# A change to a kernel

A Trainium2 kernel in raw Bass. Each change is traced through the code before it is run; then its result is given, and at the end why.

## The inputs

From the reference program:

~~~python
kernel_name = 'mk_flamingo_gated_d2_seqx_r8_4b876e'
~~~

The reference program's inputs, by name, type and shape:

~~~text
x: float32 [16, 128, 128]
ctx_1024: float32 [16, 77, 128]
g_xattn: float32 [2]
g_ffn: float32 [2]
L0_xattn_W: float32 [128, 128]
L0_xattn_b: float32 [128]
L0_ffn_input_ids: int32 [2, 64]
L0_ffn_gate_w: float32 [16, 128]
L0_ffn_gate_b: float32 [16]
L0_ffn_w13: float32 [16, 128, 128]
L0_ffn_w2: float32 [16, 128, 64]
L0_ffn_w13_s: float32 [128, 128]
L0_ffn_w2_s: float32 [128, 64]
L1_xattn_Wq: float32 [128, 128]
L1_xattn_bq: float32 [128]
L1_xattn_Wk: float32 [128, 128]
L1_xattn_bk: float32 [128]
L1_xattn_Wv: float32 [128, 128]
L1_xattn_bv: float32 [128]
L1_xattn_Wo: float32 [128, 128]
L1_xattn_bo: float32 [128]
L1_ffn_router_w: float32 [8, 128]
L1_ffn_up_proj: float32 [8, 128, 256]
L1_ffn_down_proj: float32 [8, 128, 128]
~~~

## The kernel

This version passes the check below. Parts that the changes do not touch are left out, as marked.

~~~python
from contextlib import ExitStack
import concourse.bass as bass
from concourse import mybir
F32 = mybir.dt.float32
F32R = mybir.dt.float32r
ALU = mybir.AluOpType
ACT = mybir.ActivationFunctionType
AX = mybir.AxisListType.X
P = 128
NB = 16
S = 77
GB = 4
NG = NB // GB
GT = GB * P
GS = GB * S
NH, HD = 16, 8
HG = 4
NHG = NH // HG
HK = NH * S
# ... lines 20 to 36 stand in the diff
def chunk_col(c):
# ... lines 38 to 43 stand in the diff
        k = 0
        while k < S:
            at = h % UH * S + k
            n = min(S - k, P - at % P)
            out.append((h, h // UH * CU + at // P, at % P, k, n))
            k += n
    return out
class Moe:
    def __init__(self, name, phase, experts, topk, units, shared, scale, x_base, lo_base, route_base):
        self.name, self.phase, self.E, self.K = name, phase, experts, topk
# ... lines 54 to 60 stand in the diff
            size = 4
            for n in shape[1:]:
                size *= n
            if offset is None:
                offset = at[0]
                at[0] += -(-size // 32) * 32
            place[name] = offset
            return nc.alloc_sbuf_tensor_at(name, shape, dt, offset=offset)
        place = {}
        def psum(name, shape=(P, 512)):
            return stack.enter_context(nc.psum_tensor(name, list(shape), F32))
        def sem(name):
            return stack.enter_context(nc.semaphore(name))
        X = sb("X", [P, NB * P])
        xh = sb("xh", [P, 2 * GT], F32R)
        xl = sb("xl", [P, 2 * GT], F32R)
# ... lines 77 to 84 stand in the diff
        UPL = sb("UPL", [P, 8 * 2 * P], F32R)
# ... lines 86 to 89 left out
        PX = sb("PX", [P, 2, HK], F32, place["sg"])
        kr = sb("kr", [P, NHG, NB * S])
        CN = sb("CN", [P, NB, P])
        upraw = sb("upraw", [P, 8 * 2 * P])
# ... lines 94 to 101 stand in the diff
        RQ = sb("RQ", [P, NHG, 5, 32], F32R, None)
        CB = sb("CB", [P, 4 * P + 28])
        I, B0 = CB[:, 0:P], CB[:, P:2 * P]
# ... lines 105 to 110 left out
        WXo = sb("WXo", [P, P])
        WQH = sb("WQH", [P, P], F32R)
        WQL = sb("WQL", [P, P], F32R)
        W0 = sb("W0", [P, P])
# ... lines 115 to 119 left out
        PA = sb("PA", [P, GS], F32, place["sg"] + 3 * 1280)
        ptA = sb("ptA", [S, GT], F32, place["sg"] + 4 * 1280)
        qf = sb("qf", [P, GT], F32, place["W2T"])
# ... lines 123 to 131 stand in the diff
        mhalf = sb("mhalf", [P, GB])
# ... lines 133 to 138 left out
        cmx = sb("cmx", [P, NHG, HG])
# ... lines 140 to 149 left out
        rsm = sb("rsm", [P, 2, GB])
# ... lines 151 to 160 stand in the diff
        in_id, in_ctx, in_small, in_w, in_w0, in_gw = map(sem, (
            "in_id", "in_ctx", "in_small", "in_w", "in_w0", "in_gw"))
# ... lines 163 to 169 stand in the diff
        su_mm, su_a = sem("su_mm"), sem("su_a")
        stats, aggr, var_rdy, rstd_rdy, xn_rdy, xnT, xh_rdy, xl_rdy, x_done = map(sem, (
            "stats", "aggr", "var_rdy", "rstd_rdy", "xn_rdy", "xnT", "xh_rdy", "xl_rdy", "x_done"))
        a_sc, a_max, a_exp, a_ptr, a_ptc, a_sum, a_rec, a_r, a_pv = map(sem, (
            "a_sc", "a_max", "a_exp", "a_ptr", "a_ptc", "a_sum", "a_rec", "a_r", "a_pv"))
        v_mm, v_done, k_mm, k_f, k_h, k_l, rk_mm, kr_done, ks_done = map(sem, (
            "v_mm", "v_done", "k_mm", "k_f", "k_h", "k_l", "rk_mm", "kr_done", "ks_done"))
        route = {n: sem("route_" + n) for n in (
            "mm", "add", "act", "tanh", "pair", "z", "score", "vals", "top", "keep", "rep", "msk", "w", "sum", "rec",
            "comb", "tr", "rdy")}
        rows_out = sem("rows_out")
# ... lines 181 to 189 stand in the diff
        stored = sem("stored")
        mB = Moe("B", 1, 16, 4, 8, 1, 2.5, 4, 0, 0)
        mD = Moe("D", 3, 8, 2, 8, 0, 1.0, 8, 8, 4)
        for m in (mB, mD):
            m.g_done, m.u_done = sem(m.name + "_gate"), sem(m.name + "_up")
            m.dn, m.y_cp, m.y_tr = sem(m.name + "_down"), sem(m.name + "_y_copied"), sem(m.name + "_y_turned")
            m.s_done, m.t2 = sem(m.name + "_silu"), sem(m.name + "_gated")
            m.h_done = sem(m.name + "_hidden")
        mB.wh, mB.wl, mB.wd, mB.vals, mB.rep, mB.keep = WBH, WBL, W2T, valsB, repB, keepB
        mD.wh, mD.wl, mD.wd, mD.vals, mD.rep, mD.keep = UPH, UPL, downw, valsD, repD, keepD
        mB.gcol, mB.ucol = (lambda k: k * P), (lambda k: (8 + k) * P)
        mD.gcol, mD.ucol = (lambda k: 2 * k * P), (lambda k: (2 * k + 1) * P)
        mB.gw, mD.gw = 0, 32
        mB.per, mD.per = 2, 1
        mB.ring_in0, mD.ring_in0 = 0, 16 * mB.per * NG * mB.units // RING
        mB.tg, mD.tg = 2, 3
        passed = {e: sem(f"passed_{n}") for e, n in (
            (nc.vector, "dve"), (nc.tensor, "pe"), (nc.gpsimd, "pool"))}
        def wait_apart(eng, semaphore, value):
            eng.wait_ge(semaphore, value)
            eng.sem_inc(passed[eng], 1)
# ... lines 211 to 214 left out
        pieces = value_pieces()
        block = stack.enter_context(nc.Block())
        @block.sync
        def _(sp):
# ... lines 219 to 221 left out
            for g in range(NG):
                sp.dma_start(cT[:, g * GS:(g + 1) * GS], ctxT[:, g * GS:(g + 1) * GS]).then_inc(in_ct[g], 16)
            for g in range(1, NG):
                load_x(g)
            sp.dma_start(w13raw[:], w13).then_inc(in_w13, 16)
            sp.dma_start(W2T[:], w2).then_inc(in_w2, 16)
            sp.wait_ge(vs_zero, 1)
            sp.wait_ge(v_done, NG)
            for h, c, row, key, n in pieces:
# ... lines 231 to 244 stand in the diff
                at = comb_rows[m.route_base + g]
                for t in range(GB):
                    sp.dma_start(at[0:m.E, t * P:(t + 1) * P], ct[32 * t:32 * t + m.E, :]).then_inc(rows_out, 16)
                sp.wait_ge(rows_out, 16 * GB * (m.route_base + g + 1))
                for k in range(m.units):
                    if m.units * g + k >= RING:
                        sp.wait_ge(m.h_done, START + m.units * g + k - RING + 1)
# ... lines 252 to 264 left out
            for g in range(NG):
                sp.wait_ge(x_done, START + mD.x_base + g + 1)
                sp.dma_start(out[:, g * GT:(g + 1) * GT], X[:, g * GT:(g + 1) * GT]).then_inc(stored, 16)
            sp.wait_ge(stored, 16 * NG)
        @block.gpsimd
        def _(pool):
# ... lines 271 to 273 left out
            nc.gpsimd.memset(keepB[:], LOW)
# ... lines 275 to 280 stand in the diff
                pool.wait_ge(var_rdy, n)
# ... lines 282 to 288 stand in the diff
                                        ALU.mult).then_inc(ks_done, 1)
            def split_w13(n):
                part = slice(n * GT, min(17 * P, (n + 1) * GT))
# ... lines 292 to 321 left out
            def add_bo(g):
                wait_apart(pool, xn_rdy, 2 * NG + g + 1)
                xg = X[:, bass.ds(g * GT, GT)].rearrange("p (b d) -> p b d", b=GB)
                nc.gpsimd.tensor_tensor(xg, xg, tgbo.unsqueeze(1).to_broadcast([P, GB, P]),
                                        ALU.add).then_inc(bo_add, 1)
            def norm_apply(n, g):
                wait_apart(pool, xnT, n - 1)
                rows = [xn[:].rearrange("p (b d) -> p b d", b=GB),
                        X[:, bass.ds(g * GT, GT)].rearrange("p (b d) -> p b d", b=GB)]
                nc.gpsimd.tensor_tensor(rows[0], rows[1], mv[:, :, 0:1].to_broadcast([P, GB, P]),
                                        ALU.subtract).then_inc(centred, 1)
# ... lines 333 to 357 stand in the diff
                        inv_std(2 * NG + 3 + g)
                        norm_apply(2 * NG + 3 + g, (g + 2) % NG)
            pool.wait_ge(d_set, 1)
            pool.wait_ge(kr_done, START + NG * NHG)
# ... lines 362 to 370 stand in the diff
                split_up(n)
# ... lines 372 to 378 left out
                inv_std(3 * NG + g + 2)
# ... lines 380 to 386 stand in the diff
                mm(bank[g][:, 0:GS], W0[:], cT[:, g * GS:(g + 1) * GS], start=True, stop=True).then_inc(su_mm, 1)
# ... lines 388 to 398 left out
            def a_scores(g):
                pe.wait_ge(xh_rdy, g + 1)
                mm(Ybank[:, bass.ds(slot(g), GS)], B0, cT[:, bass.ds(g * GS, GS)], start=True, stop=False,
                   skip_group_check=True)
# ... lines 403 to 461 left out
            def m_gate(m, g, k):
                split3(Gb[k % 2][:], (m.wh, m.wl), m.gcol(k), slot(g), m.g_done)
# ... lines 464 to 478 left out
            def shared_down(g):
                pe.wait_ge(w2s_lo, 1)
                wait_apart(pe, sh_lo, g + 1)
                for n in range(2):
                    mm(Ybank[:, bass.ds(slot(g), GT)], W2S[:, n, :], hst[:], start=False, stop=False,
                       skip_group_check=True)
# ... lines 485 to 490 left out
            def m_logits(m, g):
                pe.wait_ge(gw_hi, 2)
                pe.wait_ge(xl_rdy, m.lo_base + g + 1)
                for t in range(GB):
                    at, own = slot(g) + t * P, 2 * m.E * t
                    mm(Tb[:, own:own + 2 * m.E], xh[:, at:at + P], GW[:, m.gw:m.gw + 2 * m.E], start=True, stop=False)
                    i = mm(Tb[:, own:own + m.E], xl[:, at:at + P], GW[:, m.gw:m.gw + m.E], start=False, stop=True)
                i.then_inc(route["mm"], 1)
            def m_route_T(m, g):
                pe.wait_ge(route["comb"], m.route_base + g + 1)
                tr(Tb[:, 0:P], comb[:].rearrange("p t e -> p (t e)"), I).then_inc(route["tr"], 1)
# ... lines 502 to 542 left out
            pe.wait_ge(kr_done, START + NG * NHG)
            m_up(m, 0, 0, ring=False)
            m_up(m, 0, 1, ring=False)
            pe.wait_ge(x_done, START + NG)
# ... lines 547 to 553 stand in the diff
                pe.wait_ge(xl_rdy, NG + g + 1)
                for n, (wp, xp) in enumerate(((WQH, xh), (WQH, xl), (WQL, xh))):
                    i = mm(Tb[:], wp[:], xp[:, bass.ds(slot(g), GT)], start=n == 0, stop=n == 2)
                i.then_inc(q_mm, 1)
            def c_repeat(g, s):
                if s == 0:
                    pe.wait_ge(q_l, g + 1)
                pe.wait_ge(qs_done, NHG * g + s)
                mm(Tb[:], RQ[:, s, 1:5, :].rearrange("p a b -> p (a b)"), qh[:], start=True, stop=False)
                mm(Tb[:], RQ[:, s, 0:4, :].rearrange("p a b -> p (a b)"), ql[:],
                   start=False, stop=True).then_inc(qs_mm, 1)
            def c_repeat_first(s):
                if s == 0:
                    pe.wait_ge(q_l, 1)
                if s >= 2:
                    pe.wait_ge(qs_done, s - 1)
# ... lines 570 to 664 stand in the diff
                if k == 5:
                    pe.wait_ge(x_done, START + 2 * NG - 1)
                    c_repeat_first(0)
                    c_repeat_first(1)
                if k >= 6:
# ... lines 670 to 686 stand in the diff
            for g in range(1, NG - 1):
                m_body(m, g, (3 * NG + g + 2, m, g + 1))
            m_body(m, NG - 1, None)
            m_turn(m, NG - 1, Eb)
# ... lines 691 to 697 stand in the diff
            act.dma_start(CB[:, 2 * P:], consts[:, 2 * P:]).then_inc(in_small, 16)
            act.dma_start(W4[:], w4).then_inc(in_w, 16)
            act.dma_start(CN[0:S, :, :], ctx).then_inc(in_ctx, 16)
            act.dma_start(graw[:], gate_router).then_inc(in_gw, 16)
            def score_weights(g):
                act.wait_ge(su_mm, g + 1)
                A(MT[:, g * GS:(g + 1) * GS], bank[g][:, 0:GS], ACT.Copy).then_inc(su_a, 1)
            act.wait_ge(in_small, 16)
            A(tg, tg, ACT.Tanh).then_inc(tg_rdy, 1)
            A(cols[:, 1:2], cols[:, 1:2], ACT.Copy, scale=QSCALE).then_inc(tg_rdy, 1)
# ... lines 708 to 719 left out
            def a_exps(g):
                act.wait_ge(a_max, g + 1)
                act.wait_ge(a_ptr, START + g)
                for t in range(GB):
                    i = A(PA[:, t * S:(t + 1) * S], Ybank[:, bass.ds(slot(g) + t * S, S)], ACT.Exp,
                          bias=amax[:, t:t + 1])
# ... lines 726 to 758 left out
            def m_route_tanh(m, g):
                if m is mD:
                    act.wait_ge(route["z"], g + 1)
                    A(score[:, :, 0:8], lgt[:, :, 0:8], ACT.Tanh, scale=0.5).then_inc(route["tanh"], 1)
# ... lines 763 to 809 left out
            def c_query(g, to=qf):
                act.wait_ge(q_mm, g + 1)
                if to is qf:
                    act.wait_ge(q_l, g)
                A(to[:], Tb[:], ACT.Identity, bias=cols[:, 1:2], scale=QSCALE).then_inc(q_f, 1)
# ... lines 815 to 867 stand in the diff
                if k == 4:
                    c_query(0, qf0)
                if k == 6:
                    c_repeat(0, 0, bR0[0])
                    c_repeat(0, 1, bR0[1])
                if k == 7:
                    c_repeat(0, 2, bR0[0])
# ... lines 875 to 889 stand in the diff
                m_body(m, g, (3 * NG + g + 2, m, g + 1))
            m_body(m, NG - 1, None)
            m_y_copy(m, NG - 1)
# ... lines 893 to 899 stand in the diff
            heads = I.rearrange("p (s r) -> p s r", s=NHG)
            for n in (2, 3):
                V.tensor_copy(RK[:, :, n, :], heads)
            V.tensor_copy(RQ[:, :, 1, :], heads)
            V.tensor_copy(RQ[:, :, 3, :], heads).then_inc(d_set, 1)
            def xt(g, t):
                return X[:, bass.ds(g * GT + t * P, P)]
# ... lines 907 to 924 left out
            def norm_lo(n, g):
                dve.wait_ge(xh_rdy, n)
                V.tensor_tensor(xl[:, bass.ds(slot(g), GT)], Tb[:], xh[:, bass.ds(slot(g), GT)].bitcast(F32),
# ... lines 928 to 934 stand in the diff
            dve.wait_ge(in_x[0], 16)
# ... lines 936 to 979 left out
                    V.tensor_reduce(lgt[:], lg, AX, ALU.add).then_inc(route["add"], 1)
# ... lines 981 to 1010 left out
            def route_weights(m, g):
                n = m.route_base + g + 1
                E = m.E
                dve.wait_ge(route["rep"], n)
                V.tensor_tensor(comb[:, :, 0:E], m.rep[:, :, 0:E], m.vals[:, :, 0:E], ALU.is_lt).then_inc(route["msk"], 1)
                if m is mD:
                    dve.wait_ge(route["tanh"], g + 1)
                    V.tensor_scalar(score[:, :, 0:E], score[:, :, 0:E], 0.5, 0.5, ALU.mult,
                                    ALU.add).then_inc(route["score"], 1)
                    dve.wait_ge(route["msk"], n)
                    dve.wait_ge(route["score"], n)
                    V.tensor_tensor(comb[:, :, 0:E], comb[:, :, 0:E], score[:, :, 0:E], ALU.mult).then_inc(route["comb"], 1)
                    return
                dve.wait_ge(route["msk"], n)
                V.tensor_tensor(comb[:, :, 0:E], comb[:, :, 0:E], score[:, :, 0:E], ALU.mult).then_inc(route["w"], 1)
                dve.wait_ge(route["w"], n)
                V.reduce_sum(rsm[:, 0, :], comb[:, :, 0:E], AX).then_inc(route["sum"], 1)
                dve.wait_ge(route["sum"], n)
                V.reciprocal(rsm[:, 1, :], rsm[:, 0, :]).then_inc(route["rec"], 1)
                dve.wait_ge(route["rec"], n)
                V.scalar_tensor_tensor(out=comb[:, :, 0:E], in0=comb[:, :, 0:E], scalar=m.scale,
                                       in1=rsm[:, 1, :].unsqueeze(2).to_broadcast([P, GB, E]),
                                       op0=ALU.mult, op1=ALU.mult).then_inc(route["comb"], 1)
# ... lines 1034 to 1043 left out
            def m_update(m, g, src):
                dve.wait_ge(m.y_tr, START + g + 1)
                xg = X[:, bass.ds(g * GT, GT)]
                V.tensor_tensor(xg, src[:], xg, ALU.add).then_inc(x_done, 1)
# ... lines 1048 to 1118 left out
            def c_split_high(g, whole=qf, high=qh):
                dve.wait_ge(q_f, g + 1)
                dve.wait_ge(qs_mm, NHG * g)
                V.tensor_copy(high[:], whole[:]).then_inc(q_h, 1)
# ... lines 1123 to 1186 stand in the diff
                    if t == 2 and last:
# ... lines 1188 to 1209 stand in the diff
            c_body(NG - 1, False, True)
# ... lines 1211 to 1217 stand in the diff
            for g in range(NG - 1):
                m_body(m, g, (3 * NG + g + 2, m, g + 1), stats_of=g + 2 if g + 2 < NG else None,
# ... lines 1220 to 1235 stand in the diff
    w13 = f['L0_ffn_w13'].reshape(8, 2, 2, 64, P).transpose(4, 2, 0, 1, 3).reshape(P, 16 * P)
    w13_s = _np.concatenate([f['L0_ffn_w13_s'][64:P], f['L0_ffn_w13_s'][0:64]], 0).T
    w2 = f['L0_ffn_w2'].reshape(8, 2, P, 64).transpose(1, 3, 0, 2).reshape(P, 8, P)
    w2_s = _np.concatenate([f['L0_ffn_w2_s'].T, f['L0_ffn_w2_s'].T], 0).reshape(P, 1, P)
    return {
# ... lines 1241 to 1249 left out
        'down': f['L1_ffn_down_proj'].transpose(1, 0, 2),
        'consts': _np.concatenate([
# ... lines 1252 to 1259 stand in the diff
    from concourse import mybir as _mybir
# ... lines 1261 to 1269 left out
    args.append(nc.dram_tensor("comb_rows", (2 * NG, 16, GT), _mybir.dt.float32, kind="Internal").ap())
# ... lines 1271 to 1273 left out
~~~

## The check

Each version is built for the chip and then run in the instruction-level simulator with its race detector on. The run must end, and the outputs must be finite and agree with the reference within bounds. A version can fail by a data race, a semaphore race, a deadlock, NaN or inf, wrong values, a read of memory that it has not written, or a refusal by the build. The simulator fills memory that was never written with NaN and refuses most reads of bytes that still belong to an earlier tile.

## Change 1, to the kernel above

~~~diff
--- before.py
+++ after.py
@@ -20,17 +20,14 @@
 NU = 2
 UH = NH // NU
 UK = UH * S
-UD = UH * HD
+HV = HD + 1
 CU = -(-UK // P)
 NC = NU * CU
-VW = 3 * HD
 EPS = 1e-5
 START = 1
 RING = 4
 LOW = -1e30
 GONE = -3e30
-SUB_EXP = (0, 3)
-BIAS_EXP = (1, 2)
 QSCALE = float(HD) ** -0.5
 def chunk_rows(c):
     return min(P, UK - c % CU * P)
@@ -38,6 +35,8 @@
     return c // CU * UK + c % CU * P
 def chunk_head(c):
     return c % CU * P // S
+def chunk_heads(c):
+    return (c % CU * P + chunk_rows(c) - 1) // S + 1 - chunk_head(c)
 def value_pieces():
     out = []
     for h in range(NH):
@@ -54,7 +53,7 @@
         self.units, self.shared, self.scale = units, shared, scale
         self.W = experts + 8 - topk
         self.x_base, self.lo_base, self.route_base = x_base, lo_base, route_base
-def flamingo(nc, x, ctxT, ctx, w0, w4, gate_router, w13, w2, up, down, consts, vs_seed, out, comb_rows):
+def flamingo(nc, x, ctxT, ctx, w0, w4, gate_router, w13, w2, up, down, consts, out, comb_rows):
     with ExitStack() as stack:
         at = [16512]
         def sb(name, shape, dt=F32, offset=None):
@@ -77,8 +76,7 @@
         xf = sb("xf", [P, GT], F32, place["xl"])
         KS = sb("KS", [P, 2, HK], F32R)
         QS = sb("QS", [P, NHG * GT], F32R)
-        VX = sb("VX", [P, 2 * NC * P + 704])
-        VS = sb("VS", [P, NC, 3, NB, HD])
+        VS = sb("VS", [P, NC, 3, NB, HV])
         WBH = sb("WBH", [P, 17 * P], F32R)
         WBL = sb("WBL", [P, 17 * P], F32R)
         UPH = sb("UPH", [P, 8 * 2 * P], F32R)
@@ -94,8 +92,9 @@
         cT = sb("cT", [P, NB * S])
         downw = sb("downw", [P, 8, P])
         MT = sb("MT", [P, NB * S + 48])
-        pt = sb("pt", [P, NC * P], F32, place["MT"])
-        Vn = sb("Vn", [P, NH, NB, HD])
+        pt = sb("pt", [P, 2, NC * P])
+        Vn = sb("Vn", [P, NH, NB, HV])
+        ZR = sb("ZR", [P, NH * HV], F32R)
         ct = sb("ct", [P, P])
         CR = sb("CR", [P, RING, GT], F32, place["CN"])
         RK = sb("RK", [P, NHG, 6, 32], F32R)
@@ -123,9 +122,9 @@
         qh = sb("qh", [P, GT], F32R, place["W2T"] + 4 * GT)
         qf0 = sb("qf0", [P, GT], F32, place["MT"])
         qh0 = sb("qh0", [P, GT], F32R, place["MT"] + 4 * GT)
-        sumT = sb("sumT", [P, P], F32, place["Vn"])
-        recT = sb("recT", [P, P], F32, place["Vn"] + 4 * P)
-        OTs = sb("OTs", [P, P], F32, place["Vn"] + 8 * P)
+        On = sb("On", [P, NH, HD])
+        rec = sb("rec", [P, NH])
+        OTs = sb("OTs", [P, P])
         hst = sb("hst", [P, GT], F32R)
         W2S = sb("W2S", [P, 2, P], F32R)
         w13raw = sb("w13raw", [P, 17 * P])
@@ -151,10 +150,11 @@
         comb = sb("comb", [P, GB, 32])
         ysb = sb("ysb", [P, GT])
         assert at[0] <= 229344, at[0]
-        bank = [psum(f"bank{i}") for i in range(5)]
+        S4 = psum("S4", (P, 4 * 512))
+        bank = [S4[:, i * 512:(i + 1) * 512] for i in range(4)] + [psum("bank4")]
         Ybank = psum("Ybank", (P, 2 * 512))
         Tb = psum("Tb")
-        bOut = [bank[3], Ybank[:, GT:2 * GT]]
+        bO9, bOT, bWo = Ybank[:, GT:GT + NH * HV], Ybank[:, GT + 160:GT + 288], Ybank[:, GT + 288:GT + 416]
         bR0 = [Ybank[:, 0:GT], Tb[:]]
         bVn = [bank[4], Ybank[:, GT:2 * GT], bank[3], bank[0]]
         Gb, Ub, Eb = bank[0:2], bank[2:4], bank[4]
@@ -163,7 +163,7 @@
         in_x = [sem(f"in_x{g}") for g in range(NG)]
         in_ct = [sem(f"in_ct{g}") for g in range(NG)]
         gw_hi, wq_lo, w_split = sem("gw_hi"), sem("wq_lo"), sem("w_split")
-        in_w13, in_w2, in_up, in_seed, in_vs = map(sem, ("in_w13", "in_w2", "in_up", "in_seed", "in_vs"))
+        in_w13, in_w2, in_up, in_vs = map(sem, ("in_w13", "in_w2", "in_up", "in_vs"))
         built = sem("built")
         d_set = sem("d_set")
         tg_rdy = sem("tg_rdy")
@@ -181,9 +181,10 @@
         ring_in = [sem(f"ring_in{r}") for r in range(RING)]
         q_mm, q_f, q_h, q_l, qs_mm, qs_done, bo_add = map(sem, (
             "q_mm", "q_f", "q_h", "q_l", "qs_mm", "qs_done", "bo_add"))
-        c_sc, c_mx, c_sub, c_exp, c_tr, c_ev, c_pv, c_sum, c_rs, c_norm, c_wo, c_fin = map(sem, (
-            "c_sc", "c_mx", "c_sub", "c_exp", "c_tr", "c_ev", "c_pv", "c_sum", "c_rs", "c_norm", "c_wo", "c_fin"))
-        vs_zero, vx_rdy, wo_rdy = sem("vs_zero"), sem("vx_rdy"), sem("wo_rdy")
+        c_sc, c_mx, c_sub, c_exp, c_tr, c_ev, c_pv, c_rs, c_norm, c_ot, c_otc, c_wo, c_fin = map(sem, (
+            "c_sc", "c_mx", "c_sub", "c_exp", "c_tr", "c_ev", "c_pv", "c_rs", "c_norm", "c_ot", "c_otc", "c_wo",
+            "c_fin"))
+        vs_zero, wo_rdy = sem("vs_zero"), sem("wo_rdy")
         sh_up, sh_silu, sh_hid, sh_hi, sh_lo = map(sem, ("sh_up", "sh_silu", "sh_hid", "sh_hi", "sh_lo"))
         w2s_hi, w2s_lo = sem("w2s_hi"), sem("w2s_lo")
         up_split, centred = sem("up_split"), sem("centred")
@@ -231,14 +232,9 @@
                 sp.dma_start(VS[row:row + n, c, h % UH - chunk_head(c)], Vn[key:key + n, h]).then_inc(in_vs, 16)
             def later_load(n):
                 if n < 4:
-                    at = n % 2 * (NC * P // 2)
-                    half = slice(at, at + NC * P // 2)
-                    sp.dma_start(VX[:, n // 2 * NC * P:(n // 2 + 1) * NC * P][:, half],
-                                 vs_seed[:, half]).then_inc(in_seed, 16)
-                elif n < 8:
-                    sp.dma_start(upraw[:, (n - 4) * GT:(n - 3) * GT], up[:, (n - 4) * GT:(n - 3) * GT]).then_inc(in_up, 16)
-                elif n < 10:
-                    sp.dma_start(downw[:, 4 * (n - 8):4 * (n - 7), :], down[:, 4 * (n - 8):4 * (n - 7), :]).then_inc(
+                    sp.dma_start(upraw[:, n * GT:(n + 1) * GT], up[:, n * GT:(n + 1) * GT]).then_inc(in_up, 16)
+                elif n < 6:
+                    sp.dma_start(downw[:, 4 * (n - 4):4 * (n - 3), :], down[:, 4 * (n - 4):4 * (n - 3), :]).then_inc(
                         in_up, 16)
             def weight_rows(m, g):
                 sp.wait_ge(route["rdy"], m.route_base + g + 1)
@@ -275,6 +271,8 @@
             nc.gpsimd.memset(keepD[:], LOW)
             nc.gpsimd.memset(comb[:], 0.0)
             nc.gpsimd.memset(RK[:].bitcast(F32), 0.0)
+            nc.gpsimd.memset(Vn[:, :, :, HD:HV], 1.0)
+            nc.gpsimd.memset(ZR[:].bitcast(F32), 0.0)
             nc.gpsimd.memset(RQ[:].bitcast(F32), 0.0).then_inc(built, 1)
             nc.gpsimd.memset(VS[:], 0.0).then_inc(vs_zero, 1)
             def inv_std(n):
@@ -282,7 +280,7 @@
                 nc.gpsimd.tensor_tensor(rstd[:], ve[:], mhalf[:], ALU.pow).then_inc(rstd_rdy, 1)
             def expand_keys(n, par, first=False):
                 if not first:
-                    pool.wait_ge(c_sc, NHG * (n - 1))
+                    pool.wait_ge(c_sc, NU * (n - 1))
                 keys = kr[:, :, bass.ds(n * S, S)].unsqueeze(2).to_broadcast([P, NHG, HG, S])
                 heads = mask4.unsqueeze(1).unsqueeze(3).to_broadcast([P, NHG, HG, S])
                 nc.gpsimd.tensor_tensor(KS[:, par, :].rearrange("p (s h k) -> p s h k", s=NHG, h=HG), keys, heads,
@@ -333,25 +331,10 @@
                 wait_apart(pool, centred, n - 2 * NG - 1)
                 nc.gpsimd.tensor_tensor(rows[0], rows[0], rstd[:].unsqueeze(2).to_broadcast([P, GB, P]),
                                         ALU.mult).then_inc(xn_rdy, 1)
-            def place_values(n, par, first=False):
-                if not first:
-                    wait_apart(pool, c_pv, START + n - 1)
-                src = VS[:, :, :, bass.ds(n, 1), :].rearrange("p (u j) i a d -> p u j i (a d)", u=NU)
-                step = 2 * P + 3 * HD
-                half = CU * P + UD
-                for j in range(4):
-                    at = par * NC * P + j * P + chunk_head(j) * HD
-                    dst = VX[:, at:at + NU * half].rearrange("p (u r) -> p u r", u=NU)[:, :, 0:VW]
-                    nc.gpsimd.tensor_copy(dst.rearrange("p u (i d) -> p u i d", i=3), src[:, :, j])
-                at = par * NC * P + 4 * P + chunk_head(4) * HD
-                dst = VX[:, at:at + NU * half].rearrange("p (u r) -> p u r", u=NU)[:, :, 0:2 * HD]
-                nc.gpsimd.tensor_copy(dst.rearrange("p u (i d) -> p u i d", i=2), src[:, :, 4, 0:2]).then_inc(vx_rdy, 1)
             def c_body(g, last):
                 for t in range(GB):
                     if not (last and t >= GB - 2):
                         expand_keys(GB * g + t + 2, t % 2)
-                    if not (last and t == GB - 1):
-                        place_values(GB * g + t + 1, (t + 1) % 2)
                     if t == 0:
                         add_bo(g)
                     if t == GB - 1 and not last:
@@ -362,9 +345,6 @@
             expand_keys(0, 0, first=True)
             expand_keys(1, 1, first=True)
             inv_std(NG + 3)
-            pool.wait_ge(in_seed, 64)
-            pool.wait_ge(in_vs, 16 * len(pieces))
-            place_values(0, 0, first=True)
             inv_std(NG + 4)
             pool.wait_ge(in_up, 96)
             for n in range(NG):
@@ -380,7 +360,7 @@
         @block.tensor
         def _(pe):
             mm, tr = nc.tensor.matmul, nc.tensor.transpose
-            for s in (rk_mm, a_ptr, a_pv, mB.dn, mD.dn, mB.y_tr, mD.y_tr, c_tr, c_pv, c_wo):
+            for s in (rk_mm, a_ptr, a_pv, mB.dn, mD.dn, mB.y_tr, mD.y_tr, c_tr, c_pv, c_ot, c_wo):
                 pe.sem_inc(s, START)
             def setup_scores(g):
                 pe.wait_ge(in_ct[g], 16)
@@ -547,7 +527,6 @@
             m_body(m, 0, (NG + 2, m, 1))
             for g in range(1, NG - 1):
                 m_body(m, g, (NG + g + 2, m, g + 1))
-            bS3 = [bank[0], bank[1], bank[2], bank[0]]
             bP = [bank[4], Ybank[:, 0:GT], bank[4]]
             def c_query(g):
                 pe.wait_ge(wq_lo, 1)
@@ -570,95 +549,100 @@
                 mm(bR0[s % 2], RQ[:, s, 1:5, :].rearrange("p a b -> p (a b)"), qh0[:], start=True, stop=False)
                 mm(bR0[s % 2], RQ[:, s, 0:4, :].rearrange("p a b -> p (a b)"), ql[:],
                    start=False, stop=True).then_inc(qs_mm, 1)
-            def c_scores(g, t, s, first=False):
+            def c_scores(g, t, u, first=False):
                 n = GB * g + t
                 if t == 0:
-                    pe.wait_ge(qs_done, NHG * g + s + 1)
-                if s == 0:
+                    pe.wait_ge(qs_done, NHG * g + 2 * u + 2)
+                if u == 0:
                     pe.wait_ge(ks_done, n + 1)
-                    pe.wait_ge(c_sub, len(SUB_EXP) * n)
-                if s == 1 and not (t == 0 and first):
-                    pe.wait_ge(c_exp, NHG * n - 1)
-                if s == 3:
-                    pe.wait_ge(c_sub, len(SUB_EXP) * n + 1)
-                q = QS[:, s * GT + t * P:s * GT + (t + 1) * P]
-                mm(bS3[s][:, 0:HG * S], q, KS[:, t % 2, s * HG * S:(s + 1) * HG * S],
-                   start=True, stop=True).then_inc(c_sc, 1)
-            need = [2, 4, 4]
+                if not first:
+                    pe.wait_ge(c_sub, START + NU * n + u - 1)
+                for s in (2 * u, 2 * u + 1):
+                    q = QS[:, s * GT + t * P:s * GT + (t + 1) * P]
+                    i = mm(bank[s][:, 0:HG * S], q, KS[:, t % 2, s * HG * S:(s + 1) * HG * S], start=True, stop=True)
+                i.then_inc(c_sc, 1)
             def c_transpose(g, t, r):
                 n = GB * g + t
-                pe.wait_ge(c_exp, NHG * n + need[r])
+                pe.wait_ge(c_exp, NU * n + (1 if r == 0 else 2))
                 pe.wait_ge(c_ev, START + 3 * n + (1 if r == 2 else 0))
                 for c in range(4 * r, min(NC, 4 * r + 4)):
                     w = chunk_rows(c)
                     i = tr(bP[r][0:w, c % 4 * P:c % 4 * P + P], PX[:, t % 2, chunk_col(c):chunk_col(c) + w], I)
                 i.then_inc(c_tr, 1)
-            def c_mix(g, t, u, first):
+            def c_mix(g, t, first):
                 n = GB * g + t
-                if u == 0:
-                    pe.wait_ge(c_ev, START + 3 * n + 3)
-                    pe.wait_ge(vx_rdy, n + 1)
-                    if not (first and t == 0):
-                        pe.wait_ge(c_fin, START + n - 1)
-                    if first and t == 1:
-                        pe.wait_ge(x_done, START + 2 * NG)
-                for c in range(u * CU, (u + 1) * CU):
-                    w = chunk_rows(c)
-                    v = (t % 2 * NC + c) * P
-                    i = mm(bOut[t % 2][:, u * P:(u + 1) * P], VX[0:w, v:v + P], pt[0:w, c * P:(c + 1) * P],
-                           start=c % CU == 0, stop=c % CU == CU - 1)
-                if u == NU - 1:
-                    i.then_inc(c_pv, 1)
+                pe.wait_ge(c_fin, START + n)
+                if first and t == 0:
+                    pe.wait_ge(mB.y_cp, START + NG)
+                    pe.wait_ge(in_vs, 16 * len(pieces))
+                mm(bO9, RK[:, 0, 0:4, :].rearrange("p a b -> p (a b)"), ZR[:], start=True, stop=False,
+                   skip_group_check=True)
+                pe.wait_ge(c_ev, START + 3 * n + 3)
+                for c in range(NC):
+                    w, m = chunk_rows(c), chunk_heads(c)
+                    h = c // CU * UH + chunk_head(c)
+                    v = VS[0:w, c, 0:m, bass.ds(n, 1), :].rearrange("p i a d -> p i (a d)")
+                    i = mm(bO9[:, h * HV:(h + m) * HV], pt[0:w, t % 2, c * P:(c + 1) * P], v, start=False,
+                           stop=c == NC - 1, skip_group_check=True)
+                i.then_inc(c_pv, 1)
+            def c_turn(g, t):
+                n = GB * g + t
+                pe.wait_ge(c_norm, START + n + 1)
+                pe.wait_ge(c_otc, START + n)
+                tr(bOT, On[:].rearrange("p h d -> p (h d)"), I).then_inc(c_ot, 1)
             def c_project(g, t):
                 n = GB * g + t
-                pe.wait_ge(c_norm, START + n + 1)
-                mm(bOut[t % 2][:, 2 * P:3 * P], OTs[:], WXo[:], start=True, stop=True).then_inc(c_wo, 1)
+                pe.wait_ge(c_otc, START + n + 1)
+                pe.wait_ge(c_fin, START + n)
+                mm(bWo, OTs[:], WXo[:], start=True, stop=True).then_inc(c_wo, 1)
             def c_body(g, first, last):
                 for t in range(GB):
                     n1 = (g, t + 1) if t + 1 < GB else (g + 1, 0)
-                    ahead = t + 1 < GB or not last
-                    end = t == GB - 1 and last
-                    for s in range(3):
-                        if s == 0 and ahead:
-                            c_scores(*n1, 0)
-                        c_transpose(g, t, s)
-                        if t == 3 and not last and s == 0:
-                            c_repeat(g + 1, 3)
-                        if s and ahead:
-                            c_scores(*n1, s)
-                        if s == 0 and (t > 1 or not first):
-                            c_project(*((g, t - 2) if t > 1 else (g - 1, t + 2)))
-                        if s == 2 and t == 1:
-                            if not last:
-                                c_query(g + 1)
-                            else:
-                                m_logits(mD, 0)
-                        if s == 2 and end:
-                            m_route_T(mD, 0)
-                    if end:
+                    before = (g, t - 1) if t else None if first else (g - 1, GB - 1)
+                    if t < GB - 1:
+                        c_scores(*n1, 0)
+                    c_transpose(g, t, 0)
+                    if t == GB - 1 and not last:
+                        c_scores(*n1, 0)
+                    if before:
+                        c_turn(*before)
+                    if t == GB - 1 and not last:
+                        c_repeat(g + 1, 2)
+                    c_transpose(g, t, 1)
+                    if before:
+                        c_project(*before)
+                    if t < GB - 1:
+                        c_scores(*n1, 1)
+                    elif not last:
+                        c_repeat(g + 1, 3)
+                    else:
                         pe.wait_ge(up_split, 8)
                         pe.wait_ge(in_up, 96)
-                        pe.wait_ge(c_exp, NHG * NB)
+                        pe.wait_ge(c_sub, START + NU * NB)
                         m_gate(mD, 0, 0)
                         m_linear(mD, 0, 0)
-                    if ahead:
-                        c_scores(*n1, 3)
                     if t == 2 and not last:
                         c_repeat(g + 1, 0)
-                    c_mix(g, t, 0, first)
+                    c_transpose(g, t, 2)
+                    if t == 1:
+                        if last:
+                            m_logits(mD, 0)
+                        else:
+                            c_query(g + 1)
+                    if t == GB - 1:
+                        if last:
+                            m_route_T(mD, 0)
+                        else:
+                            c_scores(*n1, 1)
                     if t == 0 and first:
                         m_turn(mB, NG - 1, Tb)
-                        pe.wait_ge(x_done, START + 2 * NG)
+                    c_mix(g, t, first)
                     if t == 0:
+                        if first:
+                            pe.wait_ge(x_done, START + 2 * NG)
                         norm_T(2 * NG + 2 + g)
                     if t == 2 and not last:
                         c_repeat(g + 1, 1)
-                    if end:
-                        m_gate(mD, 0, 1)
-                        c_project(g, t - 1)
-                    c_mix(g, t, 1, first)
-                    if t == 2 and not last:
-                        c_repeat(g + 1, 2)
             def c_ahead(k):
                 if k == 3:
                     c_query(0)
@@ -670,17 +654,17 @@
                     c_repeat_first(k - 4)
                 if k == mB.units - 1:
                     pe.wait_ge(mB.h_done, START + mB.units * (NG - 1) + mB.units)
-                    for s in range(3):
-                        c_scores(0, 0, s, first=True)
+                    for u in range(NU):
+                        c_scores(0, 0, u, first=True)
             m_body(mB, NG - 1, (2 * NG + 1, None, 0), c_ahead)
             pe.wait_ge(wo_rdy, 1)
-            c_scores(0, 0, 3)
             c_body(0, True, False)
             with pe.Fori(1, NG - 1) as g:
                 c_body(g, False, False)
             c_body(NG - 1, False, True)
-            pe.wait_ge(c_fin, START + NB - 1)
+            m_gate(mD, 0, 1)
             m_linear(mD, 0, 1)
+            c_turn(NG - 1, GB - 1)
             c_project(NG - 1, GB - 1)
             m = mD
             m_body(m, 0, (3 * NG + 2, m, 1))
@@ -691,7 +675,7 @@
         @block.scalar
         def _(act):
             A = nc.scalar.activation
-            for s in (kr_done, a_ptc, c_ev, mB.y_cp, mD.y_cp):
+            for s in (kr_done, a_ptc, c_ev, c_otc, mB.y_cp, mD.y_cp):
                 act.sem_inc(s, START)
             act.dma_start(CB[:, 0:2 * P], consts[:, 0:2 * P]).then_inc(in_id, 16)
             act.dma_start(W0[:], w0).then_inc(in_w0, 16)
@@ -815,53 +799,49 @@
             def c_repeat(g, s, src=Tb):
                 act.wait_ge(qs_mm, NHG * g + s + 1)
                 A(QS[:, s * GT:(s + 1) * GT], src[:], ACT.Copy).then_inc(qs_done, 1)
-            bSa = [bank[0], bank[1], bank[2], bank[0]]
-            def c_exps(g, t, s, first=False):
+            def c_exps(g, t, u):
                 n = GB * g + t
-                p = PX[:, t % 2, s * HG * S:(s + 1) * HG * S]
-                if s in BIAS_EXP:
-                    act.wait_ge(c_mx, NHG * n + s + 1)
-                    if not first:
-                        act.wait_ge(c_tr, START + 3 * n - 3)
-                    for h in range(HG):
-                        i = A(p[:, h * S:(h + 1) * S], bSa[s][:, h * S:(h + 1) * S], ACT.Exp,
-                              bias=cmx[:, s, h:h + 1])
-                else:
-                    act.wait_ge(c_sub, len(SUB_EXP) * n + SUB_EXP.index(s) + 1)
-                    i = A(p, p, ACT.Exp)
-                i.then_inc(c_exp, 1)
+                act.wait_ge(c_sub, START + NU * n + u + 1)
+                p = PX[:, t % 2, u * UK:(u + 1) * UK]
+                A(p, p, ACT.Exp).then_inc(c_exp, 1)
             bPa = [bank[4], Ybank[:, 0:GT], bank[4]]
-            def c_copy(g, t, r):
+            def c_copy(g, t, r, first=False):
                 n = GB * g + t
                 act.wait_ge(c_tr, START + 3 * n + r + 1)
-                act.wait_ge(c_pv, START + n)
+                if not (first and t == 0):
+                    act.wait_ge(c_pv, START + n - 1)
                 w = min(NC, 4 * r + 4) * P - 4 * r * P
-                A(pt[:, 4 * r * P:4 * r * P + w], bPa[r][:, 0:w], ACT.Copy).then_inc(c_ev, 1)
-            def c_sums(g, t):
+                A(pt[:, t % 2, 4 * r * P:4 * r * P + w], bPa[r][:, 0:w], ACT.Copy).then_inc(c_ev, 1)
+            def c_turned(g, t):
                 n = GB * g + t
-                act.wait_ge(c_pv, START + n + 1)
-                act.wait_ge(c_rs, START + n)
-                A(sumT[0:UD, :], bOut[t % 2][UD:P, 0:P], ACT.Copy)
-                A(sumT[UD:P, :], bOut[t % 2][0:UD, P:2 * P], ACT.Copy).then_inc(c_sum, 1)
+                act.wait_ge(c_ot, START + n + 1)
+                act.wait_ge(c_wo, START + n)
+                A(OTs[:], bOT, ACT.Copy).then_inc(c_otc, 1)
             def c_body(g, first, last):
                 for t in range(GB):
                     n1 = (g, t + 1) if t + 1 < GB else (g + 1, 0)
+                    ahead = t + 1 < GB or not last
+                    c_copy(g, t, 0, first)
                     if t or not first:
-                        c_sums(*((g, t - 1) if t else (g - 1, GB - 1)))
-                    for r in range(3):
-                        c_copy(g, t, r)
-                        if t == 3 and not last and r == 0:
-                            c_repeat(g + 1, 3)
+                        c_turned(*((g, t - 1) if t else (g - 1, GB - 1)))
+                    if t == 3 and not last:
+                        c_repeat(g + 1, 2)
+                    if t == 3 and last:
+                        m_route_tanh(mD, 0)
+                    c_copy(g, t, 1, first)
+                    if ahead:
+                        c_exps(*n1, 0)
+                    if t in (2, 3) and not last:
+                        c_repeat(g + 1, 0 if t == 2 else 3)
+                    c_copy(g, t, 2, first)
                     if t == 1 and not last:
                         c_query(g + 1)
-                    if t == GB - 1 and last:
-                        m_route_tanh(mD, 0)
+                    if t == 3 and last:
                         m_route_copy(mD, 0)
-                    for s in range(NHG):
-                        if t + 1 < GB or not last:
-                            c_exps(*n1, s)
-                        if t == 2 and not last and s != 1:
-                            c_repeat(g + 1, (0, None, 1, 2)[s])
+                    if ahead:
+                        c_exps(*n1, 1)
+                    if t == 2 and not last:
+                        c_repeat(g + 1, 1)
                     if t == 0:
                         norm_hi(2 * NG + 2 + g, xh[:, bass.ds(slot(g + 1), GT)])
             def c_ahead(k):
@@ -875,15 +855,15 @@
                     c_repeat(0, 3, bR0[1])
             m_body(m, NG - 1, (2 * NG + 1, None, 0), c_ahead)
             m_y_copy(m, NG - 1)
-            for s in range(NHG):
-                c_exps(0, 0, s, first=True)
+            for u in range(NU):
+                c_exps(0, 0, u)
             c_body(0, True, False)
             with act.Fori(1, NG - 1) as g:
                 c_body(g, False, False)
             c_body(NG - 1, False, True)
             m_silu(mD, 0, 0)
             m_silu(mD, 0, 1)
-            c_sums(NG - 1, GB - 1)
+            c_turned(NG - 1, GB - 1)
             m = mD
             m_body(m, 0, (3 * NG + 2, m, 1), begun=2)
             with act.Fori(1, NG - 1) as g:
@@ -893,7 +873,7 @@
         @block.vector
         def _(dve):
             V = nc.vector
-            for s in (x_done, mB.h_done, mD.h_done, c_norm, c_fin, c_rs):
+            for s in (x_done, mB.h_done, mD.h_done, c_sub, c_norm, c_fin):
                 dve.sem_inc(s, START)
             dve.wait_ge(in_id, 16)
             dve.wait_ge(built, 1)
@@ -928,7 +908,7 @@
                                 ALU.subtract).then_inc(xl_rdy, 1)
             def values(g):
                 dve.wait_ge(v_mm, g + 1)
-                V.tensor_tensor(Vn[0:S, :, g * GB:(g + 1) * GB, :].rearrange("p h b d -> p b h d"),
+                V.tensor_tensor(Vn[0:S, :, g * GB:(g + 1) * GB, 0:HD].rearrange("p h b d -> p b h d"),
                                 bVn[g][0:S, :].rearrange("p (b h d) -> p b h d", b=GB, h=NH),
                                 bvr[0:S, :].rearrange("p (h d) -> p h d", h=NH).unsqueeze(1).to_broadcast(
                                     [S, GB, NH, HD]), ALU.add).then_inc(v_done, 1)
@@ -1123,64 +1103,59 @@
             def c_split_low(g, whole=qf, high=qh):
                 dve.wait_ge(q_h, g + 1)
                 V.tensor_tensor(ql[:], whole[:], high[:].bitcast(F32), ALU.subtract).then_inc(q_l, 1)
-            bSd = [bank[0], bank[1], bank[2], bank[0]]
-            def c_max(g, t, s):
+            def pair(u):
+                return S4[:, 2 * u * 512:2 * (u + 1) * 512].rearrange("p (s c) -> p s c", s=2)[:, :, 0:HG * S].rearrange(
+                    "p s (h k) -> p s h k", h=HG)
+            def c_max(g, t, u):
                 n = GB * g + t
-                dve.wait_ge(c_sc, NHG * n + s + 1)
-                V.tensor_reduce(cmx[:, s, :], bSd[s][:, 0:HG * S].rearrange("p (h k) -> p h k", h=HG), AX, ALU.max,
-                                negate=True).then_inc(c_mx, 1)
-            def c_center(g, t, s, first=False):
+                dve.wait_ge(c_sc, NU * n + u + 1)
+                V.tensor_reduce(cmx[:, 2 * u:2 * u + 2, :], pair(u), AX, ALU.max, negate=True).then_inc(c_mx, 1)
+            def c_center(g, t, u, first=False):
                 n = GB * g + t
-                dve.wait_ge(c_mx, NHG * n + s + 1)
+                dve.wait_ge(c_mx, NU * n + u + 1)
                 if not first:
                     dve.wait_ge(c_tr, START + 3 * n - 3)
-                V.tensor_tensor(PX[:, t % 2, s * HG * S:(s + 1) * HG * S].rearrange("p (h k) -> p h k", h=HG),
-                                bSd[s][:, 0:HG * S].rearrange("p (h k) -> p h k", h=HG),
-                                cmx[:, s, :].unsqueeze(2).to_broadcast([P, HG, S]), ALU.add).then_inc(c_sub, 1)
-            def c_reciprocal(g, t):
-                n = GB * g + t
-                dve.wait_ge(c_sum, n + 1)
-                V.reciprocal(recT[:], sumT[:]).then_inc(c_rs, 1)
+                V.tensor_tensor(PX[:, t % 2, u * UK:(u + 1) * UK].rearrange("p (s h k) -> p s h k", s=2, h=HG), pair(u),
+                                cmx[:, 2 * u:2 * u + 2, :].unsqueeze(3).to_broadcast([P, 2, HG, S]),
+                                ALU.add).then_inc(c_sub, 1)
             def c_normalize(g, t):
                 n = GB * g + t
-                dve.wait_ge(c_rs, START + n + 1)
-                dve.wait_ge(c_wo, START + n)
-                V.tensor_tensor(OTs[0:UD, :], bOut[t % 2][0:UD, 0:P], recT[0:UD, :], ALU.mult)
-                V.tensor_tensor(OTs[UD:P, :], bOut[t % 2][UD:P, P:2 * P], recT[UD:P, :],
+                mixed = bO9.rearrange("p (h d) -> p h d", h=NH)
+                dve.wait_ge(c_pv, START + n + 1)
+                V.reciprocal(rec[:], mixed[:, :, HD]).then_inc(c_rs, 1)
+                dve.wait_ge(c_rs, n + 1)
+                dve.wait_ge(c_ot, START + n)
+                V.tensor_tensor(On[:], mixed[:, :, 0:HD], rec[:].unsqueeze(2).to_broadcast([P, NH, HD]),
                                 ALU.mult).then_inc(c_norm, 1)
             def c_final(g, t):
                 n = GB * g + t
                 if t == 0:
                     dve.wait_ge(bo_add, g + 1)
                 dve.wait_ge(c_wo, START + n + 1)
-                V.tensor_tensor(xt(g, t), bOut[t % 2][:, 2 * P:3 * P], xt(g, t), ALU.add).then_inc(c_fin, 1)
+                V.tensor_tensor(xt(g, t), bWo, xt(g, t), ALU.add).then_inc(c_fin, 1)
             def c_body(g, first, last):
                 for t in range(GB):
                     n1 = (g, t + 1) if t + 1 < GB else (g + 1, 0)
                     before = (g, t - 1) if t else None if first else (g - 1, GB - 1)
-                    before2 = (g, t - 2) if t > 1 else None if first else (g - 1, t + 2)
                     ahead = t + 1 < GB or not last
-                    end = t == GB - 1 and last
+                    if before:
+                        c_normalize(*before)
                     if ahead:
                         c_max(*n1, 0)
-                    if before2:
-                        c_final(*before2)
-                    if ahead:
                         c_center(*n1, 0)
-                        c_max(*n1, 1)
+                    else:
+                        route_weights(mD, 0)
+                    if t == 0 and first:
+                        m_update(mB, NG - 1, Tb)
+                    if before:
+                        c_final(*before)
                     if t == 1:
                         norm_lo(2 * NG + 2 + g, g + 1)
-                    if end:
-                        route_weights(mD, 0)
                     if ahead:
-                        c_max(*n1, 2)
-                        c_max(*n1, 3)
-                        c_center(*n1, 3)
+                        c_max(*n1, 1)
+                        c_center(*n1, 1)
                     if t == GB - 1 and not last:
                         norm_stats(2 * NG + 3 + g, (g + 2) % NG)
-                    if before:
-                        c_reciprocal(*before)
-                        c_normalize(*before)
                     if t == 1 and not last:
                         c_split_high(g + 1)
                         c_split_low(g + 1)
@@ -1188,22 +1163,15 @@
                         route_add(mD, 0)
                         route_top(mD, 0)
                         route_pick(mD, 0)
-                    if t == 0 and first:
-                        m_update(mB, NG - 1, Tb)
-                    if end:
-                        c_final(g, t - 1)
             def c_ahead(k):
                 if k == 4:
                     c_split_high(0, qf0, qh0)
                     c_split_low(0, qf0, qh0)
                 if k == mB.units:
-                    for s in range(3):
-                        c_max(0, 0, s)
-                        if s in SUB_EXP:
-                            c_center(0, 0, s, first=True)
+                    for u in range(NU):
+                        c_max(0, 0, u)
+                        c_center(0, 0, u, first=True)
             m_body(m, NG - 1, (2 * NG + 1, None, 0), c_ahead, stats_of=1, apply_next=False)
-            c_max(0, 0, 3)
-            c_center(0, 0, 3, first=True)
             c_body(0, True, False)
             with dve.Fori(1, NG - 1) as g:
                 c_body(g, False, False)
@@ -1211,7 +1179,6 @@
             norm_stats(3 * NG + 2, 1)
             m = mD
             m_gated(m, 0, 0)
-            c_reciprocal(NG - 1, GB - 1)
             c_normalize(NG - 1, GB - 1)
             c_final(NG - 1, GB - 1)
             norm_apply(3 * NG + 2, 1)
@@ -1220,16 +1187,12 @@
                        begun=0 if g else 1)
             m_body(m, NG - 1, None)
             m_update(m, NG - 1, Eb)
-_INS = ['x', 'ctxT', 'ctx', 'W0', 'w4', 'gate_router', 'w13', 'w2', 'up', 'down', 'consts', 'vs_seed']
+_INS = ['x', 'ctxT', 'ctx', 'W0', 'w4', 'gate_router', 'w13', 'w2', 'up', 'down', 'consts']
 def laid_out(a):
     import numpy as _np
     f = {k: _np.asarray(v) for k, v in a.items()}
     spread = lambda v: _np.broadcast_to(v.reshape(1, -1), (P, v.size))
     across = lambda v: _np.broadcast_to(v.reshape(-1, 1), (P, P))
-    seed = _np.zeros((P, NC * P), _np.float32)
-    for h, c, row, _, n in value_pieces():
-        ones = c * P + (1 - h // UH) * UD + h % UH * HD
-        seed[row:row + n, ones:ones + HD] = 1.0
     heads = _np.zeros((P, HG), _np.float32)
     for r in range(P):
         heads[r, r % 32 // HD] = 1.0
@@ -1252,8 +1215,7 @@
             _np.eye(P, dtype=_np.float32), across(f['L0_xattn_b']), spread(f['L1_xattn_bv']),
             spread(f['L1_xattn_bo']), spread(f['L0_ffn_gate_b']), f['L0_xattn_b'].reshape(P, 1),
             f['L1_xattn_bq'].reshape(P, 1), f['L1_xattn_bk'].reshape(P, 1), _np.zeros((P, 1), _np.float32),
-            spread(f['g_xattn']), spread(f['g_ffn']), heads], 1),
-        'vs_seed': seed}
+            spread(f['g_xattn']), spread(f['g_ffn']), heads], 1)}
 def kernel(**inputs):
     import numpy as _np
     import concourse.bacc as _bacc
~~~

### Trace

1. Hunks in order.
- Constants: HV=9; UD, VW and the SUB/BIAS split go; `chunk_heads` is new.
- SBUF: VX goes; VS and Vn get width HV; pt becomes its own two-slot tensor; OTs moves out of Vn to its own place; ZR, On and rec are new.
- PSUM: banks 0-3 become slices of one S4; bO9, bOT and bWo share Ybank's second half.
- Semaphores: in_seed, c_sum and vx_rdy go; c_ot and c_otc come; c_sub gains START and c_rs loses it.
- SP: `later_load` is renumbered. Pool: two memsets, `place_values` goes.
- PE: scores by pair u, zero-then-accumulate mix, a new transpose. ACT: exp over PX only, `c_turned`. DVE: paired max/center, reciprocal of the ones column. Host: seed dropped.

2. Space. VX frees 3264*4 = 13056 bytes. Added: VS 1920, pt 10240, Vn 1024, ZR 576, On 512, rec 64, OTs 512, together 14848. Net growth is 1792 bytes. The base total is not printed, so `assert at[0] <= 229344` cannot be evaluated.

3. PSUM. S4 takes 4 banks, bank4 one, Ybank two, Tb one: eight. bO9 is columns 512-655, bOT 672-799, bWo 800-927, all inside the bank 512-1023. S4 slices at multiples of 512 fp32 are whole banks.

4. Geometry. UK=616, CU=5. Chunk starts 0,128,256,384,512 give heads 0,1,3,4,6 and `chunk_heads` 2,3,2,3,2, within VS's dimension of 3. Output columns `h*HV:(h+m)*HV` end at 144. `VS[0:w, c, 0:m, n, :]` has m*9 columns, which matches.

5. Do three matmul users of one bank destroy the accumulation? The zero matmul has `start=True`, covers all 144 columns, and sets their bits. The ten mixes use `start=False`. The Trainium skill's PSUM page says a later `first_mm` in the bank clears the bits, but `c_turn` and `c_project` lie outside `c_mix`, so none falls between zero and last mix. ZR is zero and RK is finite, so the product is 0.

6. Ones column. Pool writes `Vn[:, :, :, HD:HV]` before VS; SP waits `vs_zero` and `v_done` before copying pieces. DVE writes only `0:HD`. PE waits `in_vs` for every piece before the first mix, replacing Pool's removed wait. The removed in_seed wait guarded only VX.

7. Bank ordering in bO9/bOT/bWo. Mix n waits `c_fin, START + n`, so bWo of n-1 has been read, and final n-1 follows normalize n-1 and turned n-1. `c_turn` waits c_norm (DVE finished with bO9), `c_project` waits c_otc (ACT finished with bOT), `c_final` waits c_wo. Each access to that bank is therefore serial. The first mix also waits `mB.y_cp, START + NG`.

8. Scores. For n=1, u=0 PE waits c_sub START+1, set by center(0,0), which reads banks 0-1; u=1 waits START+2. At n=15, u=1 it waits START+30, which is center(14,1). `m_gate(mD,0,0)` waits START+32, the last center. KS: expand n waits c_sc 2(n-1), both score pairs of n-2.

9. PX and pt slots. center n waits c_tr START+3n-3, the transposes of n-2. copy n waits c_pv START+n-1, mix n-2. Transpose r=0 needs only exp half 0 (chunks 0-3); r=1 and r=2 wait both. bank4 reuse at r=2 waits c_ev START+3n+1.

10. Deadlock at t=0, first? PE: scores(1,0), T0, T1, scores(1,1), T2, m_turn, mix, x_done wait, norm_T. DVE: max/center(1,0), m_update, max/center(1,1). ACT: copy, copy, exp, copy, exp, norm_hi. m_update needs m_turn, whose predecessors need only earlier DVE centers and ACT copies. Mix needs c_ev 3, and copy 2 follows exps(1,0), already centred. No loop.

11. Middle trip g=1. At t=2, `c_repeat(2,0)` follows scores(1,3,1) on PE, and ACT overwrites QS only after qs_mm, so the old query has been read. At t=3, scores((2,0),0) waits qs_done 4*2+2, met by repeats 0 and 1 at t=2; repeat 2 precedes T1 and repeat 3 precedes T2 on PE; ACT meets them after `c_turned` and after exps(n1,0). scores(.,1) waits 12, set by then. The query at t=1 waits xl_rdy, so norm_lo has left Tb; norm_lo follows c_final(g,0), whose c_wo is issued earlier on PE.

12. Last trip t=3. DVE normalizes block 14, then `route_weights`, then final(14). PE turns, projects, gates, T2, then route_T waits comb, then mix waits c_fin START+15. ACT does `m_route_tanh` before copy 1, whose z comes from DVE at t=2. All producers precede their waiters. In the tail, c_turned follows two silus and c_norm follows m_gated(0,0); PE's gate and linear precede both.

13. Operands. `pair(u)` has three free dimensions, as the existing `values` add has. The reciprocal reads PSUM with stride 9; the multiply has one PSUM input. `dve.wait_ge(c_rs, n + 1)` fits c_rs without START. On waits c_ot START+n, OTs waits c_wo START+n.

14. Earlier first block. At k = units, DVE now centers both pairs into PX slot 0, bytes 0-4928 from sg; formerly only s=0 was written there so soon. Could a hidden buffer lie under them while the last down matmul reads it? Scores wait `mB.h_done` for all units, so sg's silu input has been consumed; the layout after sg and the order of the last down are left out. bank3 is Ub[1], also consumed by h_done. qs_done 4 is reachable: ACT performs repeats 2 and 3 at k=7. This place stays open on unseen lines.

15. Load numbering: four up and two down loads still total 96. Callers are unseen; larger n would simply do nothing.

16. No printed fault is found. The riskiest new access is the shared bank of bO9, bOT and bWo, closed by `pe.wait_ge(c_fin, START + n)`; the residual doubts are the early PX write and the space total. A pass is expected.

Verdict before the run: it passes the check (chance of passing: 73 in 100).

### Result

The version passed the check. It also gave the right result on a Trainium2 chip.

## Why change 1 passed

A near version failed with a data race:

~~~text
PsumBankConflict: PSUM bank conflict (core 0): DVE READ(Ybank) and the earlier PE WRITE(Ybank) both use PSUM bank 6, partitions 0-31, and nothing orders them: the earlier instruction is PE instruction #533 and engine DVE is only synchronized with PE instructions through #526.
Prior Instruction I-1454 :  PE Matmult wait:S[c_norm]>=3 out=[dt.float32@Ybank_set+512:[[1024, 128], [1, 144]]] in=[dt.float32r@ZR_73_set:[[144, 128], [1, 144]], dt.float32r@RK_76_set:[[768, 128], [1, 128]]] start_tensor_calc=True stop_tensor_calc=False tile_size=(128, 128) tile_position=(0, 0) 
[cut]
~~~

From that version to this one:

~~~diff
--- before.py
+++ after.py
@@ -572,5 +572,5 @@
             def c_mix(g, t, first):
                 n = GB * g + t
-                pe.wait_ge(c_norm, START + n)
+                pe.wait_ge(c_fin, START + n)
                 if first and t == 0:
                     pe.wait_ge(mB.y_cp, START + NG)
~~~

The riskiest place is `bO9`, `bOT` and `bWo` sharing the second half of Ybank: columns 512-655, 672-799 and 800-927 of one PSUM bank. In `c_body` on PE, `c_project` for block n-1 is issued before `c_mix` for block n. DVE then reads `bWo` in `c_final(n-1)`, and without a further wait PE would be free to begin the zero matmul of block n in the same bank. The columns are disjoint, but the skill's PSUM page says two engines on one bank and quadrant collide whatever the columns.

The line that prevents it is `pe.wait_ge(c_fin, START + n)`. For n=2 it waits for 3, so finals 0 and 1 have finished reading. Final n-1 comes after normalize n-1 and, through `c_wo`, after the turned copy, so the other readers of the bank are done too.

The near version waits on `c_norm` instead. Its message shows the matmul with `wait:S[c_norm]>=3`, writing 144 columns at Ybank+512 from ZR: this is `c_mix` with n=2. A DVE read of Ybank in bank 6 is unordered against it. That read is `c_final` of block 1: `c_norm` at 3 places normalize 1 before the matmul, `c_project` of block 1 already waited `c_fin` for final 0, and normalize 2 waits `c_pv`, which this same mix raises. The rule comes from the skill page and the message.

The trace in hindsight. Step 7 decided it and named the right wait; step 16 picked the same access. Step 10 is false in "predecessors need only earlier DVE centers and ACT copies": the transposes also wait `c_exp`, and scores(1,0) waits `ks_done` from Pool. Its "Mix needs c_ev 3" counts the copies and leaves out START: the wait value is START+3, which is 4. No loop appears either way.

The pass settles the space total of step 2 and, for the simulator, the early PX write of step 14; the right result on the chip is a separate observation. Step 14 rested on left-out lines for the layout and the last down matmul, and step 12 on unseen bodies for where `z` is raised.

To carry over. When a change packs several results into one PSUM bank, check that the first matmul of the next round waits for the last reader of any of them, here `c_final`, even where the columns are disjoint.
